# A change to a kernel

A Trainium2 kernel in Tile for eight cores. Each change is traced through the code before it is run; then its result is given, and at the end why.

## The inputs

From the reference program:

~~~python
kernel_name = 'mk_seq_postln_d2_jaxref_r8_7d7fcf'
~~~

The reference program's inputs, by name, type and shape, before any split over the cores:

~~~text
L0_attn_x: bfloat16 [8, 256, 128]
L0_attn_Wq: bfloat16 [128, 128]
L0_attn_bq: bfloat16 [128]
L0_attn_Wk: bfloat16 [128, 128]
L0_attn_bk: bfloat16 [128]
L0_attn_Wv: bfloat16 [128, 128]
L0_attn_bv: bfloat16 [128]
L0_attn_Wo: bfloat16 [128, 128]
L0_attn_bo: bfloat16 [128]
L0_ffn_Ws: bfloat16 [128, 8]
L0_ffn_bs: bfloat16 [8]
L0_ffn_W1: bfloat16 [8, 128, 512]
L0_ffn_b1: bfloat16 [8, 512]
L0_ffn_W2: bfloat16 [8, 512, 128]
L0_ffn_b2: bfloat16 [8, 128]
L1_attn_Wq: bfloat16 [128, 128]
L1_attn_bq: bfloat16 [128]
L1_attn_Wl: bfloat16 [128, 32]
L1_attn_bl: bfloat16 [32]
L1_attn_Wk: bfloat16 [32, 128]
L1_attn_bk: bfloat16 [128]
L1_attn_Wv: bfloat16 [32, 128]
L1_attn_bv: bfloat16 [128]
L1_attn_Wo: bfloat16 [128, 128]
L1_attn_bo: bfloat16 [128]
L1_ffn_keys: bfloat16 [16, 128]
L1_ffn_w1: bfloat16 [16, 512, 128]
L1_ffn_b1: bfloat16 [16, 512]
L1_ffn_w2: bfloat16 [16, 128, 512]
L1_ffn_b2: bfloat16 [16, 128]
L1_ffn_rw: bfloat16 [16, 128]
L1_ffn_rb: bfloat16 [16]
~~~

## The kernel

This version passes the check below.

~~~python
import contextlib
import numpy as np
import ml_dtypes
import concourse.bass as bass
from concourse import mybir
from concourse.masks import make_identity
F32 = mybir.dt.float32
BF = mybir.dt.bfloat16
F16 = mybir.dt.float16
I32 = mybir.dt.int32
AF = mybir.ActivationFunctionType
OP = mybir.AluOpType
AX = mybir.AxisListType
ET = mybir.EngineType
NH, HD, D, T2, P = 16, 8, 128, 2, 128
E0, E1, F = 8, 16, 512
NITER, NC_ = 4, 32
SC = float(1.0 / np.sqrt(8.0))
ALL8 = [list(range(8))]
def input_shard_spec():
    ax = ("core_a", "core_b", "hbm")
    return {
        "L0_attn_x": (ax, None, None),
        "L1_ffn_w1": (ax, None, None),
        "L1_ffn_w2": (ax, None, None),
        "L1_ffn_b1": (ax, None),
    }
def _tables():
    ident = np.eye(P, dtype=np.float32)
    pos = np.arange(256, dtype=np.float32).reshape(P, T2)
    inv = 1.0 / 10000.0 ** (np.arange(0, HD, 2, dtype=np.float32) / HD)
    fr = pos[:, :, None] * inv[None, None, :]
    emb = np.concatenate([fr, fr], -1)
    cosT = np.tile(np.cos(emb).transpose(2, 1, 0), (NH, 1, 1)).reshape(P, 256)
    sinT = np.tile(np.sin(emb).transpose(2, 1, 0), (NH, 1, 1)).reshape(P, 256)
    ct = np.concatenate([cosT, sinT], 1).astype(np.float32)
    pp = np.arange(P)
    frac = ((pp % NC_ + 1) / (NC_ + 1.0)).astype(np.float32)[:, None]
    e8 = (pp % 32 == 8).astype(np.float32)[:, None]
    cf = np.concatenate([frac, e8, ident], 1).astype(np.float32)
    selc = (pp[:, None] % NC_ == np.arange(NC_)[None, :]).astype(np.float16)
    sp = np.zeros((P, 2, 4, P), np.float32)
    for h in range(NH):
        gg, j = h // 4, h % 4
        for d in range(HD):
            sp[8 * h + d, 0, gg, 32 * j + d] = 1.0
            if d < 4:
                sp[8 * h + d + 4, 1, gg, 32 * j + d] = -1.0
            else:
                sp[8 * h + d - 4, 1, gg, 32 * j + d] = 1.0
    cs = sp.reshape(P, 1024).astype(ml_dtypes.bfloat16)
    return cf, ct, selc, ident.astype(ml_dtypes.bfloat16), cs
def kernel(tc, ins, outs):
    nc = tc.nc
    v, s, g, pe, sy = nc.vector, nc.scalar, nc.gpsimd, nc.tensor, nc.sync
    cf_np, ct_np, ch_np, cb_np, cs_np = _tables()
    cfd = nc.inline_tensor(cf_np, name="cft")
    ctd = nc.inline_tensor(ct_np, name="ctt")
    chd = nc.inline_tensor(ch_np, name="cht")
    cbd = nc.inline_tensor(cb_np, name="cbt")
    csd = nc.inline_tensor(cs_np, name="cst")
    out = outs[0]
    EXPLN = "natural_log_exp_and_others"
    st = contextlib.ExitStack()
    with st:
        cp = st.enter_context(tc.sbuf_pool(name="const", bufs=1))
        wk = st.enter_context(tc.sbuf_pool(name="work", bufs=1))
        st.enter_context(tc.manual_schedule(engines={ET.PE, ET.Activation, ET.DVE, ET.Pool}))
        s.preload_act_table_set(EXPLN)
        xt = cp.tile([P, T2, D], BF, name="xt")
        wn = cp.tile([P, 4, D], BF, name="wn")
        cb = cp.tile([P, 128], BF, name="cb")
        cs = cp.tile([P, 8, 128], BF, name="cs")
        ct = cp.tile([P, 2, 256], F32, name="ct")
        cf = cp.tile([P, cf_np.shape[1]], F32, name="cf")
        brow = cp.tile([1, 5, D], BF, name="brow")
        W1 = cp.tile([P, E0, F], BF, name="W1")
        W1b = cp.tile([P, E0, F], BF, name="W1b")
        W2 = cp.tile([P, E0, 4, D], BF, name="W2")
        chh = cp.tile([P, NC_], F16, name="chh")
        ws0 = cp.tile([P, 2, E0], BF, name="ws0")
        b20 = cp.tile([E0, D], BF, name="b20")
        w1n = cp.tile([P, 2, 4, D], BF, name="w1n")
        w2n = cp.tile([P, 2, F], BF, name="w2n")
        b1T1 = cp.tile([P, 2, 4], BF, name="b1T1")
        wq1 = cp.tile([P, 2, D], BF, name="wq1")
        wl1 = cp.tile([P, 2, 32], BF, name="wl1")
        for t_ in (ws0, wq1, wl1):
            v.memset(t_[:, 1], 0.0)
        wkv = cp.tile([33, 2, D], BF, name="wkv")
        wo1 = cp.tile([P, D], BF, name="wo1")
        keys = cp.tile([E1, D], BF, name="keys")
        rw = cp.tile([E1, D], BF, name="rw")
        rb = cp.tile([E1, 1], BF, name="rb")
        b21 = cp.tile([E1, D], BF, name="b21")
        sy.dma_start(out=xt[:], in_=ins["L0_attn_x"][0].rearrange("(p t) d -> p t d", t=2))
        s.dma_start(out=wn[:, 0, :], in_=ins["L0_attn_Wq"][:, :])
        sy.dma_start(out=wn[:, 1, :], in_=ins["L0_attn_Wk"][:, :])
        s.dma_start(out=wn[:, 2, :], in_=ins["L0_attn_Wv"][:, :])
        sy.dma_start(out=ct[:], in_=ctd[:, :].rearrange("p (a i) -> p a i", a=2))
        make_identity(nc, cb[:])
        for i, n in enumerate(("bq", "bk", "bv", "bo")):
            g.dma_start(out=brow[:, i, :], in_=ins["L0_attn_" + n][None, :])
        sy.dma_start(out=cs[:], in_=csd[:, :].rearrange("p (a i) -> p a i", a=8))
        sy.dma_start(out=wn[:, 3, :], in_=ins["L0_attn_Wo"][:, :])
        def load_folded(t_, w, b):
            sy.dma_start(out=t_[0:127, 0], in_=ins[w][0:127, :])
            sy.dma_start(out=t_[0:127, 1], in_=ins[w][127:128, :].to_broadcast(t_[0:127, 1].shape))
            sy.dma_start(out=t_[127:128, 0], in_=ins[b][None, :])
        load_folded(ws0, "L0_ffn_Ws", "L0_ffn_bs")
        sy.dma_start(out=cf[:], in_=cfd[:, :])
        def load_W1(h):
            es = slice(h * 4, h * 4 + 4)
            sy.dma_start(out=W1[0:127, es], in_=ins["L0_ffn_W1"][es, 0:127].rearrange("e d f -> d e f"))
        def load_W1b(h):
            es = slice(h * 4, h * 4 + 4)
            sy.dma_start(
                out=W1b[0:127, es], in_=ins["L0_ffn_W1"][es, 127, :][None].to_broadcast([127, 4, F])
            )
        sy.dma_start(out=w1n[:], in_=ins["L1_ffn_w1"].rearrange("e (p c) d -> p e c d", c=4))
        sy.dma_start(out=w2n[:], in_=ins["L1_ffn_w2"].rearrange("e d f -> d e f"))
        load_W1(0)
        load_folded(wl1, "L1_attn_Wl", "L1_attn_bl")
        load_folded(wq1, "L1_attn_Wq", "L1_attn_bq")
        for i, n in enumerate("kv"):
            sy.dma_start(out=wkv[0:32, i], in_=ins["L1_attn_W" + n][:, :])
            g.dma_start(out=wkv[32:33, i], in_=ins["L1_attn_b" + n][None, :])
        g.dma_start(out=brow[:, 4, :], in_=ins["L1_attn_bo"][None, :])
        load_W1b(0)
        sy.dma_start(out=W1[127:128], in_=ins["L0_ffn_b1"][None])
        sy.dma_start(out=keys[:], in_=ins["L1_ffn_keys"][:, :])
        sy.dma_start(out=rw[:], in_=ins["L1_ffn_rw"][:, :])
        sy.dma_start(out=rb[:], in_=ins["L1_ffn_rb"].rearrange("(p o) -> p o", o=1))
        load_W1(1)
        load_W1b(1)
        sy.dma_start(out=wo1[:], in_=ins["L1_attn_Wo"][:, :])
        sy.dma_start(out=chh[:], in_=chd[:, :])
        sy.dma_start(out=b20[:], in_=ins["L0_ffn_b2"][:, :])
        sy.dma_start(out=b21[:], in_=ins["L1_ffn_b2"][:, :])
        sy.dma_start(out=W2[:], in_=ins["L0_ffn_W2"].rearrange("e (p c) d -> p e c d", c=4))
        idb = cb[:]
        frac = cf[:, 0:1]
        e8c = cf[:, 1:2]
        idf = cf[:, 2:130]
        wrm = cp.tile([P, 256], BF, name="wrm")
        v.memset(wrm[:], 0.0)
        ones_b = cp.tile([1, 256], BF, name="ones_b")
        v.memset(ones_b[:], 1.0)
        eps = cp.tile([P, 1], F32, name="eps")
        v.memset(eps[:], 1e-5)
        ones_c = cp.tile([P, 1], BF, name="ones_c")
        v.memset(ones_c[:], 1.0)
        wlT = cp.tile([33, P], BF, name="wlT")
        v.memset(wlT[32:33, :], 0.0)
        v.memset(wlT[32:33, 127:128], 1.0)
        vaug = cp.tile([P, T2, NH, 9], BF, name="vaug")
        v.memset(vaug[:, :, :, 8:9], 1.0)
        xa = []
        for i in range(3):
            t_ = cp.tile([P, T2, D], BF if i == 1 else F32, name=f"xa{i}")
            g.memset(t_[:, :, 127:128], 1.0)
            xa.append(t_)
        xr = [cp.tile([P, T2, D], F32, name=f"xr{i}") for i in range(3)]
        def full_x(l):
            v.tensor_reduce(out=xr[l][:, :, 127], in_=xa[l][:, :, 0:127], axis=AX.X, op=OP.add, negate=True)
            g.tensor_copy(xr[l][:, :, 0:127], xa[l][:, :, 0:127])
        wqp = cp.tile([P, NH, 32], BF, name="wqp")
        wkp = cp.tile([P, NH, 32], BF, name="wkp")
        g.memset(wqp[:], 0.0)
        g.memset(wkp[:], 0.0)
        def fold_w1(i):
            es = slice(i * 2, i * 2 + 2)
            g.tensor_tensor(W1[0:127, es], W1[0:127, es], W1b[0:127, es], OP.subtract)
        g.dma_start(out=b1T1[:], in_=ins["L1_ffn_b1"].rearrange("e (p c) -> p e c", c=4))
        def fold_w1n():
            a = w1n[:].rearrange("p e c d -> p (e c) d")
            g.tensor_tensor(
                a[:, :, 0:127], a[:, :, 0:127], a[:, :, 127:128].to_broadcast([P, 8, 127]), OP.subtract
            )
            g.tensor_copy(a[:, :, 127], b1T1[:].rearrange("p e c -> p (e c)"))
        fold_w1n()
        for i in range(4):
            fold_w1(i)
        w12o = cp.tile([P, 2, 8, P], BF, name="w12o")
        w12 = cp.tile([P, E1, 8, P], BF, name="w12")
        ps = st.enter_context(tc.psum_pool(name="ps", bufs=1))
        def mt(shape, dt, name):
            return ps.tile(shape, dt, tag="m", name=name, bufs=3)
        def bg(shape, name, dt=F32):
            return ps.tile(shape, dt, tag="big", name=name, bufs=2)
        def sg(shape, dt, name):
            return ps.tile(shape, dt, tag="po", name=name, bufs=1)
        class Prep:
            def __init__(self, k):
                self.k, self.n = k, 0
            def half(self):
                if self.n == 0:
                    self.pt = mt([P, 2, 4, P], BF, "prep")
                e, k = self.n, self.k
                for c in range(4):
                    src = w1n[:, e, c, :] if k == 0 else w2n[:, e, :].rearrange("d (p c) -> d c p", c=4)[:, c, :]
                    pe.transpose(self.pt[:, e, c, :], src, idb)
                self.n += 1
                if self.n == 2:
                    v.tensor_copy(w12o[:, :, 4 * k : 4 * k + 4, :], self.pt[:])
        def warm(t_, n):
            for i in range(n):
                pe.matmul(t_[:, 0:256], wrm[:, 0:128], wrm[:], start=True, stop=True, skip_group_check=True)
        def warm_m(n):
            warm(mt([P, 512], F32, "dmy"), n)
        qkT = [cp.tile([P, 8, T2, P], BF, name=f"qkT{l}") for l in range(2)]
        PT = cp.tile([P, NH, T2, T2, P], BF, name="PT")
        chk = cp.tile([P, 2, 32], F32, name="chk")
        flag = [cp.tile([1, 1], I32, name=f"flag{l}") for l in range(2)]
        def scores(kq, qof, u):
            gg, pr = u // 2, u % 2
            pb = bg([P, 2, T2, 256], "pb")
            for kt in range(2):
                for jj in range(2):
                    j = pr * 2 + jj
                    r = slice(32 * j, 32 * j + 32)
                    pe.matmul(
                        pb[:, jj, kt, :],
                        kq[r, 4 + gg, kt, :],
                        qof(r, gg),
                        start=(kt == 0),
                        stop=(kt == 1),
                        skip_group_check=True,
                        tile_position=(32 * j, 0),
                    )
            return pb
        late_acts = []
        def probs_times_v(kq, va, qof, first, fill):
            po = sg([P, T2, NH, 16], F32, "po")
            pbs = list(first)
            for u in range(len(pbs), 2):
                pbs.append(scores(kq, qof, u))
            for u in range(8):
                h0 = u * 2
                s.activation(PT[:, h0 : h0 + 2], pbs[u][:], AF.Exp, scale=SC)
                if u < 6:
                    pbs.append(scores(kq, qof, u + 2))
                for h in (h0, h0 + 1):
                    for t in range(2):
                        for kt in range(2):
                            pe.matmul(
                                po[:, t, h, 0:9],
                                PT[:, h, kt, t, :],
                                va[:, kt, h, :],
                                start=(kt == 0),
                                stop=(kt == 1),
                                skip_group_check=True,
                            )
                if u in fill:
                    fill[u]()
            for f in late_acts:
                f()
            late_acts.clear()
            return po
        def residual(res, bo):
            pp = mt([P, T2, D], F32, "pp")
            ppf = pp[:].rearrange("p t d -> p (t d)")
            pe.matmul(ppf, res[0], res[1].rearrange("p t d -> p (t d)"), start=True, stop=False, skip_group_check=True)
            pe.matmul(
                pp[:], ones_b[:, 0:128], bo[:, None, :].to_broadcast([1, T2, D]),
                start=False, stop=False, skip_group_check=True,
            )
            return pp
        def attn_out(po, wo, pp, flag_t, mid=None, mid2=None):
            ri = wk.tile([P, T2, NH], F32, name="ri", tag="ri", bufs=1)
            v.reciprocal(ri[:], po[:, :, :, 8])
            oo = wk.tile([P, T2, D], BF, name="oo", tag="oo", bufs=1)
            v.tensor_mul(
                oo[:].rearrange("p t (h d) -> p (t h) d", d=8),
                po[:].rearrange("p t h c -> p (t h) c")[:, :, 0:8],
                ri[:].rearrange("p t h -> p (t h)")[:, :, None].to_broadcast([P, 32, 8]),
            )
            if callable(pp):
                pp = pp()
            if mid is not None:
                mid()
            pt = mt([P, T2, P], BF, "pt")
            for t in range(2):
                pe.transpose(pt[:, t, :], oo[:, t, :], idb)
            oT = wk.tile([P, T2, P], BF, name="oT", tag="oT", bufs=1)
            v.tensor_copy(oT[:], pt[:])
            if flag_t is not None:
                ck = wk.tile([P, 2, 32], BF, name="ck", tag="ck", bufs=1)
                cs_ = wk.tile([P, 1], F32, name="cs_", tag="cs_", bufs=1)
                csb = wk.tile([P, 1], BF, name="csb", tag="csb", bufs=1)
                v.tensor_copy(chk[:, 0], po[:, :, :, 8])
                v.tensor_copy(chk[:, 1], ri[:])
                v.tensor_scalar(ck[:], chk[:], 1e-30, None, OP.is_ge, OP.add, accum_out=cs_[:])
                v.tensor_copy(csb[:], cs_[:])
            if mid2 is not None:
                mid2()
            for t in range(2):
                pe.matmul(pp[:, t, :], oT[:, t, :], wo, start=False, stop=True, skip_group_check=True)
            if flag_t is not None:
                pf = mt([1, 1], F32, "pf")
                pe.matmul(pf[:], csb[:], ones_c[:], start=True, stop=True)
                s.copy(flag_t[:], pf[:])
            return pp
        def layernorm(y, dst, w=D, full=None, mid=None):
            bst = wk.tile([P, T2, 6], F32, name="bst", tag="bst", bufs=1)
            mv = wk.tile([P, T2, 2], F32, name="mv", tag="mv", bufs=2)
            rs = wk.tile([P, T2], F32, name="rs", tag="rs", bufs=2)
            for t in range(2):
                v.bn_stats(bst[:, t], y[:, t, :])
            for t in range(2):
                v.bn_aggr(mv[:, t], bst[:, t])
            if mid is not None:
                mid()
            s.activation(rs[:], mv[:, :, 1], AF.Ln, bias=eps[:])
            s.activation(rs[:], rs[:], AF.Exp, scale=-0.5)
            def apply(o, n):
                for t in range(2):
                    v.tensor_scalar(
                        o[:, t, 0:n], y[:, t, 0:n], mv[:, t, 0:1], rs[:, t : t + 1], OP.subtract, OP.mult
                    )
            apply(dst, w)
            if full is not None:
                return lambda: apply(full, D)
        def safe_attention(l, kq, va, wo, bo, res, dst):
            v.tensor_scalar(kq[:, 4:8], kq[:, 4:8], e8c, None, OP.add)
            kqv = kq[:].rearrange("p (w g) t i -> p w g (t i)", w=2)
            vav = va[:].rearrange("p t (g j) c -> p t g (j c)", g=4)
            mp = wk.tile([P, T2, 4, 32], BF, name="mp", tag="mp", bufs=1)
            v.memset(mp[:], 0.0)
            kst = wk.tile([P, 2, 256], BF, name="kst", tag="kst", bufs=1)
            vst = wk.tile([P, T2, 36], BF, name="vst", tag="vst", bufs=1)
            pst = wk.tile([P, 4, T2, 256], BF, name="pst", tag="pst", bufs=1)
            po = wk.tile([P, T2, NH, 9], F32, name="pos", tag="pos", bufs=1)
            pov = po[:].rearrange("p t (g j) c -> p t g (j c)", g=4)
            with tc.For_i(0, 4, hint_engines=()) as gg:
                one = bass.ds(gg, 1)
                v.tensor_copy(kst[:], kqv[:, :, one, :].rearrange("p w o i -> p w (o i)"))
                v.tensor_copy(vst[:], vav[:, :, one, :].rearrange("p t o i -> p t (o i)"))
                for w in range(2):
                    for pr in range(2):
                        pa = bg([P, 2, T2, 256], "pa")
                        for t in range(2):
                            for jj in range(2):
                                r = slice(32 * (pr * 2 + jj), 32 * (pr * 2 + jj) + 32)
                                pe.matmul(
                                    pa[:, jj, t, :],
                                    kst[r, w, t * 128 : t * 128 + 128],
                                    kst[r, 1 - w, :],
                                    start=(t == 0),
                                    stop=(t == 1),
                                    skip_group_check=True,
                                    tile_position=(r.start, 0),
                                )
                        js = slice(pr * 2, pr * 2 + 2)
                        if w == 0:
                            v.tensor_reduce(
                                out=mp[:, :, js, 8],
                                in_=pa[:].rearrange("p h t k -> p t h k"),
                                axis=AX.X,
                                op=OP.max,
                                negate=True,
                            )
                        else:
                            s.activation(pst[:, js], pa[:], AF.Exp, scale=SC)
                    if w == 0:
                        pm = mt([P, T2, P], BF, "pm")
                        for t in range(2):
                            pe.transpose(pm[:, t, :], mp[:, t], idb)
                        v.tensor_tensor(kst[:, 0], pm[:].rearrange("p t i -> p (t i)"), kst[:, 0], OP.add)
                pg = mt([P, T2, 4, 9], F32, "pog")
                for j in range(4):
                    for t in range(2):
                        for kt in range(2):
                            pe.matmul(
                                pg[:, t, j, :],
                                pst[:, j, kt, t * 128 : t * 128 + 128],
                                vst[:, kt, j * 9 : j * 9 + 9],
                                start=(kt == 0),
                                stop=(kt == 1),
                                skip_group_check=True,
                            )
                v.tensor_copy(
                    pov[:, :, one, :].rearrange("p t o i -> p t (o i)"), pg[:].rearrange("p t j c -> p t (j c)")
                )
            y = attn_out(po, wo, residual(res, bo), None)
            layernorm(y, dst, 127)
        def load_flag(l):
            return nc.values_load(
                flag[l][:],
                engines=[ET.PE, ET.Activation, ET.DVE, ET.Pool, ET.SP],
                min_val=0,
                max_val=8192,
                skip_runtime_bounds_check_because="a count of 8192 comparisons",
            )
        def fallback(l, bad, *a):
            with tc.If(bad >= 8192, preferred_fallthrough_block=False, label=f"fb{l}") as c:
                pass
            with c.Else():
                s.preload_act_table_set(EXPLN)
                safe_attention(l, *a)
                if l == 1:
                    s.preload_act_table(AF.Gelu)
        wsf = cp.tile([P, E0], F32, name="wsf")
        wvp = cp.tile([P, D], BF, name="wvp")
        wg1 = cp.tile([P, E1], F32, name="wg1")
        dmy = bg([P, 512], "dmy")
        warm(dmy, 13)
        px = mt([P, T2, P], BF, "px")
        pw_ = bg([P, 3, P], "pw_", BF)
        pA = mt([P, 2, 256], F32, "pA")
        pv = mt([P, T2, D], F32, "pv")
        xT = wk.tile([P, T2, P], BF, name="xT")
        wT0 = wk.tile([P, 3, D], BF, name="wT0")
        woT0 = cp.tile([P, D], BF, name="woT0")
        for t in range(2):
            pe.transpose(px[:, t, :], xt[:, t, :], idb)
        v.tensor_copy(xT[:], px[:])
        warm(dmy, 1)
        for i in range(2):
            pe.transpose(pw_[:, i, :], wn[:, i, :], idb)
        v.tensor_copy(wT0[:, 0:2], pw_[:, 0:2, :])
        for i in range(2):
            pe.matmul(pA[:, i, :], brow[:, i, :], ones_b[:], start=(i == 0), stop=False, skip_group_check=True)
        for i in range(2):
            pe.matmul(pA[:, i, :], wT0[:, i, :], xT[:], start=False, stop=True, skip_group_check=True)
        tcs = wk.tile([P, 2, 2, 256], BF, name="tcs")
        for i in range(2):
            for a in range(2):
                v.tensor_tensor(tcs[:, i, a], pA[:, i, :], ct[:, a, :], OP.mult)
        pe.transpose(pw_[:, 2, :], wn[:, 2, :], idb)
        s.copy(wT0[:, 2], pw_[:, 2, :])
        pe.matmul(
            pv[:], ones_b[:, 0:128], brow[:, 2:3, :].to_broadcast([1, T2, D]),
            start=True, stop=False, skip_group_check=True,
        )
        for t in range(2):
            pe.matmul(pv[:, t, :], xT[:, t, :], wT0[:, 2, :], start=False, stop=True, skip_group_check=True)
        kq = qkT[0]
        qof = lambda r, gg: kq[r, gg, :, :]
        kqv = kq[:].rearrange("p (w g) t i -> p g w (t i)", w=2)
        sps = {}
        def spread(gg, eng, part=(0, 1)):
            if 0 in part:
                sps[gg] = mt([P, 2, 256], F32, "sp")
            sp = sps[gg]
            for i in part:
                for a in range(2):
                    pe.matmul(
                        sp[:, i, :], cs[:, a * 4 + gg, :], tcs[:, i, a],
                        start=(a == 0), stop=(a == 1), skip_group_check=True,
                    )
            if 1 in part:
                eng(kqv[:, gg], sp[:])
        dmy = bg([P, 512], "dmy")
        for i, eng in enumerate((s.copy, v.tensor_copy)):
            sp0 = mt([P, 256], F32, "sp0")
            for a in range(2):
                pe.matmul(
                    sp0[:], cs[:, a * 4, :], tcs[:, i, a], start=(a == 0), stop=(a == 1), skip_group_check=True
                )
                if i == 0:
                    warm(dmy, 1)
            eng(kqv[:, 0, i], sp0[:])
        warm(dmy, 3)
        first = [scores(kq, qof, u) for u in range(2)]
        v.tensor_copy(vaug[:, :, :, 0:8], pv[:].rearrange("p t (h d) -> p t h d", d=8))
        spread(1, v.tensor_copy)
        spread(2, v.tensor_copy)
        def fill_wo():
            pw = mt([P, P], BF, "pw")
            pe.transpose(pw[:], wn[:, 3, :], idb)
            v.tensor_copy(woT0[:], pw[:])
        def fill_fold():
            v.tensor_tensor(wsf[:], ws0[:, 0], ws0[:, 1], OP.subtract)
            v.tensor_tensor(wlf[:], wl1[:, 0], wl1[:, 1], OP.subtract)
        wlf = wk.tile([P, 32], BF, name="wlf")
        def fold_l1a():
            pwl = mt([32, P], BF, "pwl")
            pe.transpose(pwl[:], wlf[:], idb)
            v.tensor_copy(wlT[0:32, :], pwl[:])
            q3 = lambda i: wq1[:, i].rearrange("p (h d) -> p h d", d=8)
            v.tensor_tensor(wqp[:, :, 0:8], q3(0), q3(1), OP.subtract)
        def fold_l1b():
            pkv = mt([P, 2, D], F32, "pkv")
            pe.matmul(
                pkv[:].rearrange("p a d -> p (a d)"), wlT[:], wkv[:].rearrange("p a d -> p (a d)"),
                start=True, stop=True, skip_group_check=True,
            )
            late_acts.append(lambda: s.copy(wkp[:, :, 0:8], pkv[:, 0, :].rearrange("p (h d) -> p h d", d=8)))
            late_acts.append(lambda: s.copy(wvp[:], pkv[:, 1, :]))
        wgn = wk.tile([E1, P], F32, name="wgn")
        def fold_r1a():
            r2 = wk.tile([E1, P], F32, name="r2")
            kk = wk.tile([E1, P], F32, name="kk")
            k2 = wk.tile([E1, 1], F32, name="k2")
            v.scalar_tensor_tensor(r2[:], keys[:], 2.0, rw[:], OP.mult, OP.add)
            v.tensor_mul(kk[:], keys[:], keys[:])
            v.tensor_reduce(out=k2[:], in_=kk[:], axis=AX.X, op=OP.add)
            v.tensor_scalar(wgn[:, 0:127], r2[:, 0:127], r2[:, 127:128], None, OP.subtract)
            v.tensor_tensor(wgn[:, 127:128], rb[:], k2[:], OP.subtract)
        def fold_r1b():
            pg = mt([P, E1], F32, "pg")
            pe.transpose(pg[:], wgn[:], idf[0:E1, 0:E1])
            late_acts.append(lambda: s.copy(wg1[:], pg[:]))
        pps = []
        fill = {
            0: lambda: spread(3, None, (0,)),
            1: lambda: spread(3, v.tensor_copy, (1,)),
            2: lambda: (p1.half(), fill_fold(), warm_m(1)),
            3: lambda: (p1.half(), fill_wo(), fold_r1a()),
            4: lambda: (p0.half(), fold_l1a(), warm_m(1)),
            5: lambda: (p0.half(), warm_m(1)),
            6: lambda: (fold_l1b(), fold_r1b(), warm_m(1)),
        }
        p1, p0 = Prep(1), Prep(0)
        po = probs_times_v(kq, vaug, qof, first, fill)
        dmy = bg([P, 512], "dmy")
        y = attn_out(
            po, woT0[:], lambda: residual((idb, xt[:]), brow[:, 3, :]), flag[0],
            mid=lambda: warm(dmy, 4), mid2=lambda: warm(dmy, 3),
        )
        warm(dmy, 4)
        layernorm(y, xa[0], 127)
        bad = load_flag(0)
        fallback(0, bad, qkT[0], vaug, woT0[:], brow[:, 3, :], (idb, xt[:]), xa[0])
        warm(sg([P, 512], F32, "dmy"), 4)
        ptx = mt([P, T2, P], F32, "ptx")
        for t in range(2):
            pe.transpose(ptx[:, t, :], xa[0][:, t, :], idf)
        x1Tf = wk.tile([P, T2, P], F32, name="x1Tf")
        x1T = wk.tile([P, T2, P], BF, name="x1T")
        v.tensor_copy(x1Tf[:], ptx[:])
        s.copy(x1T[:], ptx[:])
        pr0 = mt([P, T2, E0], F32, "pr0")
        for t in range(2):
            pe.matmul(pr0[:, t, :], x1Tf[:, t, :], wsf[:], start=True, stop=True, skip_group_check=True)
        mx = wk.tile([P, T2], F32, name="mx")
        v.tensor_reduce(out=mx[:], in_=pr0[:], axis=AX.X, op=OP.max, negate=True)
        el = wk.tile([P, T2, E0], F32, name="el")
        sm = wk.tile([P, T2], F32, name="sm")
        for t in range(2):
            s.activation(el[:, t], pr0[:, t, :], AF.Exp, bias=mx[:, t : t + 1], accum_out=sm[:, t : t + 1])
        s.preload_act_table(AF.Gelu_apprx_tanh)
        rsm = wk.tile([P, T2], F32, name="rsm")
        v.reciprocal(rsm[:], sm[:])
        pet = cp.tile([P, E0, T2], F32, name="pet")
        pte = pet[:].rearrange("p e t -> p t e")
        v.tensor_tensor(pte, el[:], rsm[:, :, None].to_broadcast([P, T2, E0]), OP.mult)
        full_x(0)
        mine = cp.tile([P, 8, T2], F32, name="mine")
        with tc.collective(replica_groups=ALL8, shared_outs=[mine[:]], sems=1) as cc:
            (recv,) = cc.sems
            cc.remote_dma_broadcast_einops(mine[:], pet[:], remote_sem=recv, rearrange="R p S f -> S p R f")
            cc.wait_inc(recv, 16, acquire=[mine[:]])
        def up(e, halves=(0, 1)):
            if 0 in halves:
                hs.append(wk.tile([P, 4, 256], BF, name="hT", tag="hT", bufs=3))
            hT = hs[e]
            w1e = W1[:, e, :].rearrange("d (p c) -> d c p", c=4)
            for hf in halves:
                ph = mt([P, 2, 256], F32, "ph")
                for c in range(2):
                    pe.matmul(
                        ph[:, c, :], w1e[:, hf * 2 + c, :], x1T[:], start=True, stop=True, skip_group_check=True
                    )
                s.activation(hT[:, hf * 2 : hf * 2 + 2, :], ph[:], AF.Gelu_apprx_tanh)
        def down(e, hT):
            pe_out = pout[e // 4][:, e % 4] if e < 6 else pout[2][:, e - 6]
            for t in range(2):
                for c in range(4):
                    pe.matmul(
                        pe_out[:, t, :],
                        hT[:, c, t * 128 : t * 128 + 128],
                        W2[:, e, c, :],
                        start=(c == 0),
                        stop=(c == 3),
                        skip_group_check=True,
                    )
        hs = []
        up(0)
        up(1, (0,))
        pout = [bg([P, 4, T2, D], f"out{i}") for i in range(2)]
        warm(sg([P, 512], F32, "dmy"), 6)
        pE = sg([P, 4, P], F32, "pE")
        mcol = mine[:].rearrange("p s t -> p (s t)").rearrange("p (c j) -> p j c", j=4)
        mrep = wk.tile([P, 4, 4, NC_], F32, name="mrep")
        lo = wk.tile([P, 1], F32, name="lo")
        v.memset(lo[:], 0.0)
        thr = wk.tile([P, 1], F32, name="thr")
        v.tensor_copy(thr[:], frac)
        for j in range(4):
            v.tensor_copy(mrep[:, j], mcol[:, j, :, None].to_broadcast([P, 4, NC_]))
            pe.transpose(pE[:, j, :], mrep[:, j], idf)
        junk = wk.tile([P, 512], BF, name="junk")
        def search(it):
            Wn = (NC_ + 1.0) ** -(it + 1)
            cnt = wk.tile([P, 1], F16, name="cnt", tag="cnt", bufs=2)
            with nc.allow_low_precision(reason="counts up to 512 are exact in fp16"):
                v.tensor_scalar(
                    junk[:], pE[:].rearrange("p j i -> p (j i)"), thr[:], None, OP.is_ge, OP.add, accum_out=cnt[:]
                )
            pre = wk.tile([P, 1], F32, name="pre", tag="pre", bufs=2)
            if it < NITER - 1:
                v.scalar_tensor_tensor(pre[:], frac, Wn, lo[:], OP.mult, OP.add)
            pc = pout[1][:, 2, 0, 0:NC_]
            pe.matmul(pc, cnt[:].to_broadcast([P, P]), chh[:], start=True, stop=True)
            n = wk.tile([P, 1], F32, name="n", tag="n", bufs=2)
            j4 = wk.tile([P, NC_], F32, name="j4", tag="j4", bufs=2)
            v.tensor_scalar(j4[:], pc, 255.5, None, OP.is_ge, OP.add, accum_out=n[:])
            if it < NITER - 1:
                v.scalar_tensor_tensor(thr[:], n[:], Wn, pre[:], OP.mult, OP.add)
            v.scalar_tensor_tensor(lo[:], n[:], Wn, lo[:], OP.mult, OP.add)
        def share_thr():
            thr8 = cp.tile([P, 8, 1], F32, name="thr8")
            with tc.collective(replica_groups=ALL8, shared_outs=[thr8[:]], sems=1) as cc:
                (recv,) = cc.sems
                cc.remote_dma_broadcast_einops(thr8[:], lo[:], remote_sem=recv, repeat="R p f -> S p R f")
                cc.wait_inc(recv, 16, acquire=[thr8[:]])
            with tc.collective(replica_groups=ALL8, shared_outs=[w12[:]], sems=1) as cc:
                (recv,) = cc.sems
                cc.remote_dma_broadcast_einops(
                    w12[:].rearrange("p (r e) c f -> p r (e c f)", r=8), w12o[:].rearrange("p e c f -> p (e c f)"),
                    remote_sem=recv, repeat="R p f -> S p R f",
                )
                cc.wait_inc(recv, 16, acquire=[w12[:]])
            return thr8
        def gates():
            wgt = wk.tile([P, T2, E0], F32, name="wgt")
            v.tensor_tensor(wgt[:], pte, thr8[:].rearrange("p e o -> p o e").to_broadcast([P, T2, E0]), OP.is_ge)
            v.tensor_mul(wgt[:], wgt[:], pte)
            pwt = mt([E0, T2, P], F32, "pwt")
            for t in range(2):
                pe.transpose(pwt[:, t, :], wgt[:, t, :], idf)
            return wgt, pwt
        for e in range(E0):
            if e + 1 < E0:
                up(e + 1, (1,) if e == 0 else (0, 1))
            if e == 2:
                search(1)
            if e == 5:
                search(3)
                pout.append(sg([P, 2, T2, D], F32, "out2"))
            if e == 6:
                py = mt([P, T2, D], F32, "py")
                pyf = py[:].rearrange("p t d -> p (t d)")
                pe.matmul(
                    pyf, idf, xr[0][:].rearrange("p t d -> p (t d)"), start=True, stop=False, skip_group_check=True
                )
            if e == 7:
                wgt, pwt = gates()
            down(e, hs[e])
            if e == 6:
                thr8 = share_thr()
            if e == 0:
                search(0)
            if e == 3:
                search(2)
        wgT = wk.tile([E0, T2, P], BF, name="wgT")
        tmps = {}
        def scale_v(e0, ne):
            src = pout[e0 // 4][:, e0 % 4 : e0 % 4 + ne] if e0 < 6 else pout[2][:, e0 - 6 : e0 - 6 + ne]
            t_ = wk.tile([P, ne, T2, D], BF, name=f"tmp{e0}")
            v.tensor_tensor(
                t_[:],
                src,
                wgt[:, :, e0 : e0 + ne].rearrange("p t e -> p e t")[:, :, :, None].to_broadcast([P, ne, T2, D]),
                OP.mult,
            )
            for i in range(ne):
                tmps[e0 + i] = t_[:, i]
        def scale_s(e):
            t_ = wk.tile([P, T2, D], BF, name=f"tmp{e}")
            for t in range(2):
                s.activation(t_[:, t, :], pout[e // 4][:, e % 4, t, :], AF.Identity, scale=wgt[:, t, e : e + 1])
            tmps[e] = t_[:]
        def add_up(e, stop=False):
            pe.matmul(
                pyf, idb, tmps[e].rearrange("p t d -> p (t d)"), start=False, stop=stop, skip_group_check=True
            )
        scale_v(0, 2)
        scale_s(4)
        scale_s(5)
        scale_v(2, 2)
        s.copy(wgT[:], pwt[:])
        s.preload_act_table_set(EXPLN)
        scale_v(6, 1)
        scale_v(7, 1)
        for e in (0, 1, 4, 2, 3, 5):
            add_up(e)
        for t in range(2):
            pe.matmul(py[:, t, :], wgT[:, t, :], b20[:], start=False, stop=False, skip_group_check=True)
        for e in (6, 7):
            add_up(e, e == 7)
        late = layernorm(py, xa[1], 127, xr[1])
        warm(bg([P, 512], "dmy"), 12)
        x2T = wk.tile([P, T2, P], BF, name="x2T")
        ptx = mt([P, T2, P], BF, "ptx2")
        for t in range(2):
            pe.transpose(ptx[:, t, :], xa[1][:, t, :], idb)
        v.tensor_copy(x2T[:], ptx[:])
        dmy = bg([P, 512], "dmy")
        warm(dmy, 2)
        kq1 = qkT[1]
        qof1 = lambda r, gg: kq1[r, gg, :, :]
        def project(gg, eng):
            pqk = mt([P, 2, 256], F32, "pqk")
            pe.matmul(pqk[:, 0], wqp[:, gg * 4 : gg * 4 + 4, :], x2T[:], start=True, stop=True, skip_group_check=True)
            pe.matmul(pqk[:, 1], wkp[:, gg * 4 : gg * 4 + 4, :], x2T[:], start=True, stop=True, skip_group_check=True)
            eng(kq1[:].rearrange("p (w g) t i -> p g w (t i)", w=2)[:, gg], pqk[:])
        for i, (w_, eng) in enumerate(((wqp, s.copy), (wkp, v.tensor_copy))):
            pqk0 = mt([P, 256], F32, "pqk0")
            pe.matmul(pqk0[:], w_[:, 0:4, :], x2T[:], start=True, stop=True, skip_group_check=True)
            eng(kq1[:].rearrange("p (w g) t i -> p g w (t i)", w=2)[:, 0, i], pqk0[:])
        first = [scores(kq1, qof1, u) for u in range(2)]
        pv = mt([P, T2, D], F32, "pv1")
        for t in range(2):
            pe.matmul(pv[:, t, :], x2T[:, t, :], wvp[:], start=True, stop=True, skip_group_check=True)
        v.tensor_copy(vaug[:, :, :, 0:8], pv[:].rearrange("p t (h d) -> p t h d", d=8))
        project(1, v.tensor_copy)
        project(2, v.tensor_copy)
        warm_m(2)
        late()
        pps = []
        def res_half(t):
            if t == 0:
                pps.append(mt([P, T2, D], F32, "pp"))
            pe.matmul(pps[0][:, t, :], idf, xr[1][:, t, :], start=(t == 0), stop=False, skip_group_check=True)
        def res_bias():
            pp = pps[0]
            pe.matmul(
                pp[:], ones_b[:, 0:128], brow[:, 4, None, :].to_broadcast([1, T2, D]),
                start=False, stop=False, skip_group_check=True,
            )
            return pp
        fill = {
            0: lambda: (project(3, v.tensor_copy), warm_m(1)),
            1: lambda: (res_half(0), warm_m(1)),
            2: lambda: (res_half(1), warm_m(1)),
            3: lambda: warm_m(3),
            4: lambda: warm_m(2),
            5: lambda: warm_m(3),
            6: lambda: warm_m(2),
        }
        po = probs_times_v(kq1, vaug, qof1, first, fill)
        dmy = bg([P, 512], "dmy")
        y = attn_out(po, wo1[:], res_bias, flag[1], mid=lambda: warm(dmy, 5), mid2=lambda: warm(dmy, 3))
        warm(dmy, 4)
        layernorm(y, xa[2], 127)
        s.preload_act_table(AF.Gelu)
        bad = load_flag(1)
        fallback(1, bad, qkT[1], vaug, wo1[:], brow[:, 4, :], (idf, xr[1][:]), xa[2])
        warm(sg([P, 512], F32, "dmy"), 4)
        ptx = mt([P, T2, P], F32, "ptx3")
        for t in range(2):
            pe.transpose(ptx[:, t, :], xa[2][:, t, :], idf)
        x3Tf = wk.tile([P, T2, P], F32, name="x3Tf")
        x3T = wk.tile([P, T2, P], BF, name="x3T")
        s.copy(x3T[:], ptx[:])
        v.tensor_copy(x3Tf[:], ptx[:])
        full_x(2)
        def up1(e, mid=None):
            hT = wk.tile([P, 4, 256], BF, name="hT", tag="hT", bufs=3)
            for hf in range(2):
                sh = [P, 2, 256]
                ph = sg(sh, F32, "ph4") if (2 * e + hf) % 4 == 3 else mt(sh, F32, "ph4")
                for c in range(2):
                    pe.matmul(
                        ph[:, c, :], w12[:, e, 2 * hf + c, :], x3T[:], start=True, stop=True, skip_group_check=True
                    )
                s.activation(hT[:, 2 * hf : 2 * hf + 2], ph[:], AF.Gelu)
                if hf == 0 and mid is not None:
                    mid()
            return hT
        hs = [up1(0)]
        pr1 = bg([P, T2, E1], "pr1")
        for t in range(2):
            pe.matmul(pr1[:, t, :], x3Tf[:, t, :], wg1[:], start=True, stop=True, skip_group_check=True)
        lg = pr1
        m8 = wk.tile([P, T2, 8], F32, name="m8")
        for t in range(2):
            v.max(m8[:, t, :], lg[:, t, :])
        ex = wk.tile([P, T2, E1], F32, name="ex")
        v.tensor_tensor(ex[:], lg[:], m8[:, :, 0:1].to_broadcast([P, T2, E1]), OP.subtract)
        hs.append(up1(1, lambda: s.activation(ex[:], ex[:], AF.Tanh, scale=0.5)))
        w1g = wk.tile([P, T2, E1], F32, name="w1g")
        v.tensor_tensor(w1g[:], lg[:], m8[:, :, 3:4].to_broadcast([P, T2, E1]), OP.is_ge)
        den = wk.tile([P, T2, E1], F32, name="den")
        v.tensor_scalar(den[:], ex[:], -1.0, 1.0, OP.mult, OP.add)
        v.reciprocal(den[:], den[:])
        v.scalar_tensor_tensor(ex[:], ex[:], 1.0, den[:], OP.add, OP.mult)
        v.tensor_mul(w1g[:], w1g[:], ex[:])
        sm1 = wk.tile([P, T2], F32, name="sm1")
        v.tensor_reduce(out=sm1[:], in_=w1g[:], axis=AX.X, op=OP.add)
        rsm1 = wk.tile([P, T2], F32, name="rsm1")
        v.reciprocal(rsm1[:], sm1[:])
        v.tensor_tensor(w1g[:], w1g[:], rsm1[:, :, None].to_broadcast([P, T2, E1]), OP.mult)
        y = wk.tile([P, T2, D], F32, name="ysum")
        def down1(e):
            if e < 4 and e % 2:
                po = pos[e - 1][1]
            else:
                po = bg([P, 2 if e < 4 else 1, T2, D], "po1")
            full, po = po, po[:, e % 2 if e < 4 else 0]
            for c in range(4):
                for t in range(2):
                    pe.matmul(
                        po[:, t, :],
                        hs[e][:, c, t * 128 : t * 128 + 128],
                        w12[:, e, 4 + c, :],
                        start=(c == 0 and t == 0),
                        stop=(c == 3),
                        skip_group_check=True,
                    )
            return po, full
        pos = []
        for e in range(E1):
            pos.append(down1(e))
            if e + 2 < E1:
                hs.append(up1(e + 2))
            if e == 6:
                pwT = bg([E1, T2, P], "pwT")
                for t in range(2):
                    pe.transpose(pwT[:, t, :], w1g[:, t, :], idf)
                wT1 = wk.tile([E1, T2, P], BF, name="wT1")
                v.tensor_copy(wT1[:], pwT[:])
            if e == 7:
                pb2 = bg([P, T2, D], "pb2")
                for t in range(2):
                    pe.matmul(pb2[:, t, :], wT1[:, t, :], b21[:], start=True, stop=True, skip_group_check=True)
            if e >= 3:
                for ee in (0, 1, 2, 3) if e == 3 else (e,):
                    for t in range(2):
                        v.scalar_tensor_tensor(
                            y[:, t, :], pos[ee][0][:, t, :], w1g[:, t, ee : ee + 1],
                            (xr[2] if ee == 0 else y)[:, t, :], OP.mult, OP.add,
                        )
            if e == 7:
                v.tensor_tensor(y[:], y[:], pb2[:], OP.add)
        s.preload_act_table_set(EXPLN)
        yo = cp.tile([P, T2, D], BF, name="yo")
        layernorm(y, yo)
        gath = cp.tile([P, 8, T2 * D], BF, name="gath")
        outv = out[:, :, :].rearrange("r (p t) d -> p r (t d)", t=2)
        with tc.collective(replica_groups=ALL8, shared_outs=[gath[0:64], gath[64:128]], sems=2) as cc:
            hv = [slice(0, 64), slice(64, 128)]
            for i, h in enumerate(hv):
                cc.remote_dma_broadcast_einops(
                    gath[h], yo[h].rearrange("p t d -> p (t d)"), remote_sem=cc.sems[i], repeat="R p f -> S p R f"
                )
            for i, h in enumerate(hv):
                cc.wait_inc(cc.sems[i], 16, acquire=[gath[h]])
        for i, h in enumerate(hv):
            (sy if i == 0 else s).dma_start(out=outv[h], in_=gath[h])
~~~

## The check

Each version is built for the chip and then run in the instruction-level simulator with its race detector on. The run must end, and the outputs must be finite and agree with the reference within bounds. A version can fail by a data race, a semaphore race, a deadlock, NaN or inf, wrong values, a read of memory that it has not written, or a refusal by the build. The simulator fills memory that was never written with NaN and refuses most reads of bytes that still belong to an earlier tile. Tile gives a tile its slot at its first write; tiles of one tag take their slots in the order in which the code first writes them, while other ready work may be reordered; a deadlock over slots is found when the kernel is built.

## Change 1, to the kernel above

~~~diff
--- before.py
+++ after.py
@@ -253,9 +253,6 @@
                             )
                 if u in fill:
                     fill[u]()
-            for f in late_acts:
-                f()
-            late_acts.clear()
             return po
         def residual(res, bo):
             pp = mt([P, T2, D], F32, "pp")
@@ -266,7 +263,7 @@
                 start=False, stop=False, skip_group_check=True,
             )
             return pp
-        def attn_out(po, wo, pp, flag_t, mid=None, mid2=None):
+        def attn_out(po, wo, pp, flag_t, mid=None, mid2=None, mid3=None):
             ri = wk.tile([P, T2, NH], F32, name="ri", tag="ri", bufs=1)
             v.reciprocal(ri[:], po[:, :, :, 8])
             oo = wk.tile([P, T2, D], BF, name="oo", tag="oo", bufs=1)
@@ -296,6 +293,8 @@
                 mid2()
             for t in range(2):
                 pe.matmul(pp[:, t, :], oT[:, t, :], wo, start=False, stop=True, skip_group_check=True)
+            if mid3 is not None:
+                mid3()
             if flag_t is not None:
                 pf = mt([1, 1], F32, "pf")
                 pe.matmul(pf[:], csb[:], ones_c[:], start=True, stop=True)
@@ -481,13 +480,15 @@
             q3 = lambda i: wq1[:, i].rearrange("p (h d) -> p h d", d=8)
             v.tensor_tensor(wqp[:, :, 0:8], q3(0), q3(1), OP.subtract)
         def fold_l1b():
-            pkv = mt([P, 2, D], F32, "pkv")
+            pkg = mt([P, 2 * D + E1], F32, "pkg")
+            pkv = pkg[:, 0 : 2 * D].rearrange("p (a d) -> p a d", a=2)
             pe.matmul(
-                pkv[:].rearrange("p a d -> p (a d)"), wlT[:], wkv[:].rearrange("p a d -> p (a d)"),
+                pkg[:, 0 : 2 * D], wlT[:], wkv[:].rearrange("p a d -> p (a d)"),
                 start=True, stop=True, skip_group_check=True,
             )
             late_acts.append(lambda: s.copy(wkp[:, :, 0:8], pkv[:, 0, :].rearrange("p (h d) -> p h d", d=8)))
             late_acts.append(lambda: s.copy(wvp[:], pkv[:, 1, :]))
+            return pkg
         wgn = wk.tile([E1, P], F32, name="wgn")
         def fold_r1a():
             r2 = wk.tile([E1, P], F32, name="r2")
@@ -499,18 +500,18 @@
             v.tensor_scalar(wgn[:, 0:127], r2[:, 0:127], r2[:, 127:128], None, OP.subtract)
             v.tensor_tensor(wgn[:, 127:128], rb[:], k2[:], OP.subtract)
         def fold_r1b():
-            pg = mt([P, E1], F32, "pg")
-            pe.transpose(pg[:], wgn[:], idf[0:E1, 0:E1])
-            late_acts.append(lambda: s.copy(wg1[:], pg[:]))
+            pg = fold_l1b()[:, 2 * D :]
+            pe.transpose(pg, wgn[:], idf[0:E1, 0:E1])
+            late_acts.append(lambda: s.copy(wg1[:], pg))
         pps = []
         fill = {
             0: lambda: spread(3, None, (0,)),
             1: lambda: spread(3, v.tensor_copy, (1,)),
             2: lambda: (p1.half(), fill_fold(), warm_m(1)),
             3: lambda: (p1.half(), fill_wo(), fold_r1a()),
-            4: lambda: (p0.half(), fold_l1a(), warm_m(1)),
+            4: lambda: (p0.half(), warm_m(1)),
             5: lambda: (p0.half(), warm_m(1)),
-            6: lambda: (fold_l1b(), fold_r1b(), warm_m(1)),
+            6: lambda: (fold_l1a(), warm_m(1)),
         }
         p1, p0 = Prep(1), Prep(0)
         po = probs_times_v(kq, vaug, qof, first, fill)
@@ -518,12 +519,16 @@
         y = attn_out(
             po, woT0[:], lambda: residual((idb, xt[:]), brow[:, 3, :]), flag[0],
             mid=lambda: warm(dmy, 4), mid2=lambda: warm(dmy, 3),
+            mid3=fold_r1b,
         )
-        warm(dmy, 4)
+        warm(dmy, 5)
         layernorm(y, xa[0], 127)
+        for f in late_acts:
+            f()
         bad = load_flag(0)
         fallback(0, bad, qkT[0], vaug, woT0[:], brow[:, 3, :], (idb, xt[:]), xa[0])
         warm(sg([P, 512], F32, "dmy"), 4)
+        dmy = sg([P, 512], F32, "dmy")
         ptx = mt([P, T2, P], F32, "ptx")
         for t in range(2):
             pe.transpose(ptx[:, t, :], xa[0][:, t, :], idf)
@@ -532,6 +537,7 @@
         v.tensor_copy(x1Tf[:], ptx[:])
         s.copy(x1T[:], ptx[:])
         pr0 = mt([P, T2, E0], F32, "pr0")
+        warm(dmy, 3)
         for t in range(2):
             pe.matmul(pr0[:, t, :], x1Tf[:, t, :], wsf[:], start=True, stop=True, skip_group_check=True)
         mx = wk.tile([P, T2], F32, name="mx")
@@ -580,7 +586,7 @@
         up(0)
         up(1, (0,))
         pout = [bg([P, 4, T2, D], f"out{i}") for i in range(2)]
-        warm(sg([P, 512], F32, "dmy"), 6)
+        warm(dmy, 6)
         pE = sg([P, 4, P], F32, "pE")
         mcol = mine[:].rearrange("p s t -> p (s t)").rearrange("p (c j) -> p j c", j=4)
         mrep = wk.tile([P, 4, 4, NC_], F32, name="mrep")
@@ -602,7 +608,7 @@
             pre = wk.tile([P, 1], F32, name="pre", tag="pre", bufs=2)
             if it < NITER - 1:
                 v.scalar_tensor_tensor(pre[:], frac, Wn, lo[:], OP.mult, OP.add)
-            pc = pout[1][:, 2, 0, 0:NC_]
+            pc = mt([P, NC_], F32, "pc")[:] if it == 3 else pout[1][:, 2, 0, 0:NC_]
             pe.matmul(pc, cnt[:].to_broadcast([P, P]), chh[:], start=True, stop=True)
             n = wk.tile([P, 1], F32, name="n", tag="n", bufs=2)
             j4 = wk.tile([P, NC_], F32, name="j4", tag="j4", bufs=2)
@@ -692,7 +698,7 @@
         for e in (6, 7):
             add_up(e, e == 7)
         late = layernorm(py, xa[1], 127, xr[1])
-        warm(bg([P, 512], "dmy"), 12)
+        warm(bg([P, 512], "dmy"), 15)
         x2T = wk.tile([P, T2, P], BF, name="x2T")
         ptx = mt([P, T2, P], BF, "ptx2")
         for t in range(2):
@@ -711,6 +717,7 @@
             pqk0 = mt([P, 256], F32, "pqk0")
             pe.matmul(pqk0[:], w_[:, 0:4, :], x2T[:], start=True, stop=True, skip_group_check=True)
             eng(kq1[:].rearrange("p (w g) t i -> p g w (t i)", w=2)[:, 0, i], pqk0[:])
+        warm(dmy, 3)
         first = [scores(kq1, qof1, u) for u in range(2)]
         pv = mt([P, T2, D], F32, "pv1")
         for t in range(2):
@@ -743,7 +750,8 @@
         }
         po = probs_times_v(kq1, vaug, qof1, first, fill)
         dmy = bg([P, 512], "dmy")
-        y = attn_out(po, wo1[:], res_bias, flag[1], mid=lambda: warm(dmy, 5), mid2=lambda: warm(dmy, 3))
+        y = attn_out(po, wo1[:], res_bias, flag[1], mid=lambda: warm(dmy, 5), mid2=lambda: warm(dmy, 3),
+                     mid3=lambda: warm(dmy, 3))
         warm(dmy, 4)
         layernorm(y, xa[2], 127)
         s.preload_act_table(AF.Gelu)
@@ -822,7 +830,7 @@
                 for t in range(2):
                     pe.transpose(pwT[:, t, :], w1g[:, t, :], idf)
                 wT1 = wk.tile([E1, T2, P], BF, name="wT1")
-                v.tensor_copy(wT1[:], pwT[:])
+                s.copy(wT1[:], pwT[:])
             if e == 7:
                 pb2 = bg([P, T2, D], "pb2")
                 for t in range(2):
@@ -841,8 +849,8 @@
         layernorm(y, yo)
         gath = cp.tile([P, 8, T2 * D], BF, name="gath")
         outv = out[:, :, :].rearrange("r (p t) d -> p r (t d)", t=2)
-        with tc.collective(replica_groups=ALL8, shared_outs=[gath[0:64], gath[64:128]], sems=2) as cc:
-            hv = [slice(0, 64), slice(64, 128)]
+        hv = [slice(32 * i, 32 * i + 32) for i in range(4)]
+        with tc.collective(replica_groups=ALL8, shared_outs=[gath[h] for h in hv], sems=4) as cc:
             for i, h in enumerate(hv):
                 cc.remote_dma_broadcast_einops(
                     gath[h], yo[h].rearrange("p t d -> p (t d)"), remote_sem=cc.sems[i], repeat="R p f -> S p R f"
@@ -850,4 +858,4 @@
             for i, h in enumerate(hv):
                 cc.wait_inc(cc.sems[i], 16, acquire=[gath[h]])
         for i, h in enumerate(hv):
-            (sy if i == 0 else s).dma_start(out=outv[h], in_=gath[h])
+            (s if i % 2 else sy).dma_start(out=outv[h], in_=gath[h])
~~~

### Trace

1. The diff, in order.
 - `probs_times_v` no longer runs `late_acts`.
 - `attn_out` gains `mid3`, called after the `wo` matmuls and before `pf`.
 - `fold_l1b` writes `pkg` [128, 272] F32 (tag m). `fold_r1b` calls `fold_l1b` and transposes into columns 256:272.
 - `fold_l1a` moves from fill 4 to fill 6. `fold_l1b`/`fold_r1b` leave fill 6 and become layer 0's `mid3`.
 - The late copies run after the first `layernorm`, with no clear.
 - A named `dmy` (tag po) is shared by two warm calls, and some warm counts change.
 - `search(3)` takes its own m tile for `pc`.
 - Layer 1 gets extra warms on tag big.
 - `wT1` is copied by ScalarE.
 - The final broadcast uses four 32-partition slices and 4 semaphores. The four stores alternate between `sy` and `s`.

2. Late copies: are `wkp`, `wvp` and `wg1` written before use? Layer 0's `fold_r1b` appends three lambdas, in the order wkp, wvp, wg1. `for f in late_acts: f()` runs once, before `load_flag(0)`. The readers come later: `wkp` in the `pqk0` loop, `wvp` in `pv1`, `wg1` in `pr1`. The copies lie outside the `If`, so they run on either path. The list stays filled, but no later line iterates it: layer 1's `probs_times_v` has lost its loop and safe attention never had one. Each copy runs once.

3. Inputs of the moved folds. `wlf` is written by `fill_fold` in fill 2. Fill 6 transposes it and copies it to `wlT[0:32]`, and row 32 comes from the early memsets. `wgn` is written in fill 3 by `fold_r1a`. All of this precedes `mid3` in code. `wqp` is also written in fill 6, ahead of layer 1's use. Every operand has its writer before its first read.

4. `pkg` in one bank: 272 × 4 = 1088 B, below 2048. The matmul with `start=True` fills columns 0:256, and then the transpose writes 256:272. Could the transpose destroy the first part? The Trainium skill's PSUM page says that a first matmul's flag clears the written bits of the bank and not its data. Nothing accumulates onto columns 0:256 afterwards. If the transpose carries no such flag, the bits of columns 256:272 are already clear, so it overwrites. Both cases give right values. ScalarE reads the bank only after both PE writes, through tracked dependencies.

5. Tag m has 3 slots. In layer 0's `attn_out` the first writes come in the order `pp`, `pt`, `pkg`, `pf`. Does `pf` have to wait for `pp`? If it did, the ring would be: `pf` waits for `layernorm` on DVE, which waits for `rs` on ScalarE, which is queued behind `s.copy(flag_t[:], pf[:])`, which waits for `pf`. That would be a deadlock. Slots, however, come from a free pool. The passing layer 1 confirms it: `pp` is first written in fill 1 and stays live while fills 1 to 6 write six m dummies, which strict rotation over 3 could not do. Here `pp` holds slot 0, `pkg` slot 2, and `pt` slot 1 until `v.tensor_copy(oT[:], pt[:])`. The `wo` matmuls already need `oT`, so slot 1 is free by the time of `pf`. `pkg` itself takes the third slot, whose previous dummy or `pwl` is finished. The ring does not form.

6. Does `pkg` held past `layernorm` block anything? ScalarE order is: flag copy, Ln, Exp, then the three copies. Between `pf` and those copies no m tile is written; `warm(dmy, 5)` uses tag big. The fallback's `pm`, `pog`, `pp` and `pt` start after the release.

7. The late-bound name `dmy`: layer 0's `mid`/`mid2` lambdas run while `dmy` is the big tile, before the rebinding to `sg`. The tag po sequence is attention `po`, anonymous dummy (4 warms), `dmy` (3 warms, then 6), `pE`, `out2`. `pE` is first written after the 6 warms, and nothing touches `dmy` after that. `up(0)` and `up(1, (0,))` between the two warms use only tag m. One slot suffices.

8. `search(3)`: at e=5, `up(6)` writes two `ph` tiles and then `pc` needs an m slot. Gelu of up(6) needs an `hT` slot: hT(6) replaces hT(3), and `down(3)` was issued at e=3. The `pc` matmul waits for `cnt` from DVE, and `j4` on DVE reads `pc`; no later work feeds either. At e=6 `up(7)` and `py`, then at e=7 `pwt`, find slots as `ph` and `pc` release. The matmul fills all 32 columns before `v.tensor_scalar(j4[:], pc, ...)`. The other searches still use `pout[1][:, 2, 0]`, byte 2048 of that tile, its second bank, while experts 4 and 5 use the first.

9. Layer 1 warms: after the `pqk0` loop, `warm(dmy, 3)` writes the big tile of `warm(dmy, 2)`. Both `scores` tiles follow, one in the other slot and one in `dmy`'s after release. In `mid3` the name is the new big tile, followed by `warm(dmy, 4)`. No access follows a release.

10. `s.copy(wT1[:], pwT[:])`: ScalarE may read PSUM and write SBUF. Copy is a filler in every table set by the ScalarE page of the Trainium skill, so Gelu's set is not at risk. At e=6 ScalarE has up1(8)'s Gelus ahead, whose matmuls PE issued before the `pwT` transposes. `pwT` takes the big slot of `pos[5]`, freed by DVE at e=5. At e=7 `down1(7)` takes `pos[6]`'s slot after its DVE step, or `pwT`'s. `pb2` reads `wT1` after up1(9), whose `ph` slots depend on Gelus of up1(7) ahead of the copy. The chain runs one way.

11. Final gather: the slices 0:32, 32:64, 64:96 and 96:128 cover `gath` and `yo` once. Each has its own semaphore and `wait_inc(cc.sems[i], 16, acquire=[gath[h]])`. The passing code waits for 16 with 128-partition and 64-partition payloads alike, so the count does not follow the partition count. The broadcast's own code is not printed. The stores read acquired slices and write disjoint parts of `out`.

12. Weighing: no fault was found. The riskiest new access is `pkg` as a fourth m tile around `pf`; the `oT` copy that frees `pt` closes it, with free-pool slots. Residual doubt lies in the unprinted four-semaphore broadcast. The forecast is a pass.

Verdict before the run: it passes the check (chance of passing: 88 in 100).

### Result

The version passed the check.

## Why change 1 passed

A near version deadlocked:

~~~text
concourse.bass_interp.DeadlockException: Deadlock detected!
Tile pf_490 (needed by I-491, InstMatmult from kernel.py::300) is waiting for a slot of tag 'm' of pool 'ps' (bufs=3); all of that tag's slots are held by pg_488, pkv_486, pp_462.
If the tiles on a line above must be live at the same time, raise bufs= for their tag or give some of them another tag.
Core 0, ins I-492, InstTensorCopy from kernel.py::301 deadlocked waiting for instruction I-491, InstMatmult from kernel.py::300 to complete in instruction I-492
Core 0, ins I-493, InstMatmult from kernel.py::208 deadlocked waiting for instruction I-491, InstMatmult from kernel.py::300 to start in instruction I-493
[cut]
~~~

From that version to this one:

~~~diff
--- before.py
+++ after.py
@@ -481,11 +481,13 @@
             v.tensor_tensor(wqp[:, :, 0:8], q3(0), q3(1), OP.subtract)
         def fold_l1b():
-            pkv = mt([P, 2, D], F32, "pkv")
+            pkg = mt([P, 2 * D + E1], F32, "pkg")
+            pkv = pkg[:, 0 : 2 * D].rearrange("p (a d) -> p a d", a=2)
             pe.matmul(
-                pkv[:].rearrange("p a d -> p (a d)"), wlT[:], wkv[:].rearrange("p a d -> p (a d)"),
+                pkg[:, 0 : 2 * D], wlT[:], wkv[:].rearrange("p a d -> p (a d)"),
                 start=True, stop=True, skip_group_check=True,
             )
             late_acts.append(lambda: s.copy(wkp[:, :, 0:8], pkv[:, 0, :].rearrange("p (h d) -> p h d", d=8)))
             late_acts.append(lambda: s.copy(wvp[:], pkv[:, 1, :]))
+            return pkg
         wgn = wk.tile([E1, P], F32, name="wgn")
         def fold_r1a():
@@ -499,7 +501,7 @@
             v.tensor_tensor(wgn[:, 127:128], rb[:], k2[:], OP.subtract)
         def fold_r1b():
-            pg = mt([P, E1], F32, "pg")
-            pe.transpose(pg[:], wgn[:], idf[0:E1, 0:E1])
-            late_acts.append(lambda: s.copy(wg1[:], pg[:]))
+            pg = fold_l1b()[:, 2 * D :]
+            pe.transpose(pg, wgn[:], idf[0:E1, 0:E1])
+            late_acts.append(lambda: s.copy(wg1[:], pg))
         pps = []
         fill = {
@@ -518,5 +520,5 @@
             po, woT0[:], lambda: residual((idb, xt[:]), brow[:, 3, :]), flag[0],
             mid=lambda: warm(dmy, 4), mid2=lambda: warm(dmy, 3),
-            mid3=lambda: (fold_l1b(), fold_r1b()),
+            mid3=fold_r1b,
         )
         warm(dmy, 5)
~~~

The place most likely to break is the three-slot tag m between `mid3` and `pf`. When `pf` is written, `pp` is still live, because `layernorm` has yet to read it. The late copies that release the folded projections come only after that `layernorm`, and its `rs` activations stand on ScalarE behind `s.copy(flag_t[:], pf[:])`.

The near version put two m tiles there, `pkv` and `pg`. Its message lists the holders as `pg_488, pkv_486, pp_462`, with `pf_490` waiting. I-491 at line 300 is the `pf` matmul, and I-492 at line 301, the next line of the code, is the flag copy that stands ahead of the late copies on ScalarE. So neither `pkv` nor `pg` could be released before `pf`, nor could `pp`, whose `layernorm` needs the `rs` queued behind the same copy, and `pf` could not start until one of the three was released.

The passing version writes both results into one tile: `pkg = mt([P, 2 * D + E1], F32, "pkg")`, 272 fp32 columns, 1088 B of a 2048 B bank. `pp` and `pkg` then hold two slots. The third is `pt`'s, free after `v.tensor_copy(oT[:], pt[:])`, on which the `wo` matmuls already depend.

The rule comes from the message: tiles of one tag that must be live together may not exceed `bufs`. Sharing the bank keeps the values because, by the PSUM page, a first matmul's flag clears bits and not data, and nothing accumulates onto columns 0:256 later.

The trace in hindsight. The forecast was right. Step 5 decided it: it found the ring through `pf`, ScalarE and `layernorm`, and counted `pp`, `pkg` and a freed `pt`. The near message lists `pp` and, in place of `pkg`, both `pkv` and `pg` as holders, and shows the copy of `pf` waiting; the link through `layernorm` is read from the code, not from the printed lines.

Step 11 is right that "the passing code waits for 16 with 128-partition and 64-partition payloads alike, so the count does not follow the partition count". The 16 is made up of 2 from each of 8 senders to every receiver's semaphore, which the trace did not name.

Step 5's premise that slots come from a free pool was inferred from layer 1's long-lived `pp`. The message's list of holders agrees with it. The run settles the doubt left in step 12 about the four-semaphore broadcast, in the simulator; on a chip it is not run.

To carry over. When a PSUM tile's readers are moved behind a later instruction, count the tiles of its tag that are live at each first write in between, and check whether the release waits, through an engine's queue, on the tile that needs the slot.
